# A change to a kernel

A Trainium2 kernel in Tile for eight cores. Each change is traced through the code before it is run; then its result is given, and at the end why.

## The inputs

From the reference program:

~~~python
kernel_name = 'mk_prb_d2_jaxref_r8_932597'
~~~

The reference program's inputs, by name, type and shape, before any split over the cores:

~~~text
L0_attn_x: bfloat16 [2, 1024, 512]
L0_attn_Wq: bfloat16 [512, 512]
L0_attn_bq: bfloat16 [512]
L0_attn_Wk: bfloat16 [512, 16]
L0_attn_bk: bfloat16 [16]
L0_attn_Wv: bfloat16 [512, 16]
L0_attn_bv: bfloat16 [16]
L0_attn_Wo: bfloat16 [512, 512]
L0_attn_bo: bfloat16 [512]
L0_ffn_w_gate_up: bfloat16 [2752, 512]
L0_ffn_w_down: bfloat16 [512, 1376]
L1_attn_Wq: bfloat16 [512, 512]
L1_attn_Wk: bfloat16 [512, 128]
L1_attn_Wv: bfloat16 [512, 128]
L1_attn_Wo: bfloat16 [512, 512]
L1_ffn_W_base: bfloat16 [512, 512]
L1_ffn_b_base: bfloat16 [512]
L1_ffn_W_router: bfloat16 [8, 512]
L1_ffn_lora_A: bfloat16 [8, 16, 512]
L1_ffn_lora_B: bfloat16 [8, 512, 16]
~~~

## The kernel

This version passes the check below. Parts that the changes do not touch are left out, as marked.

~~~python
import numpy as np
from concourse import bass, mybir
BF = mybir.dt.bfloat16
F32 = mybir.dt.float32
U32 = mybir.dt.uint32
ACT = mybir.ActivationFunctionType
OP = mybir.AluOpType
EPS = 1e-5
WGU = 4 * 344
WMI = 4 * 81
WDN = 12 * 64
WLB = 64
WTOT = WGU + WMI + WDN + WLB
OM = WGU
OD = WGU + WMI
OL = WGU + WMI + WDN
KV0 = 256 + 34
KV1 = 128 + 136
def input_shard_spec():
    s = ("core_a", "core_b", "hbm")
    return {
        "L0_ffn_w_gate_up": (s, None),
        "L0_ffn_w_down": (s, None),
        "L1_ffn_W_base": (s, None),
        "L1_ffn_W_router": (s, None),
        "L1_ffn_lora_A": (s, None, None),
        "L1_ffn_lora_B": (None, s, None),
    }
def _rope_tables():
    inv = 1.0 / 10000.0 ** (np.arange(0, 16, 2, dtype=np.float32) / np.float32(16))
    ang = np.arange(1024, dtype=np.float32)[:, None] * inv[None, :].astype(np.float32)
    cos, sin = np.cos(ang).astype(np.float32), np.sin(ang).astype(np.float32)
    r = np.arange(128)
    pair = (r % 16) // 2
    c = cos[:, pair].T
    s = sin[:, pair].T * np.where(r % 2 == 0, 1.0, -1.0)[:, None]
    both = np.stack([c, s]).astype(np.float32)
    return np.ascontiguousarray(both.reshape(2, 128, 8, 128).transpose(2, 1, 0, 3))
def _perm():
    p = np.zeros((128, 128), np.float32)
    r = np.arange(128)
    p[r, r ^ 1] = 1.0
    return p
def _fallback_tables():
    q = 128.0 * np.arange(8, dtype=np.float32)[:, None, None] + np.arange(128, dtype=np.float32)[None, :, None]
    rel = q - 128.0 * np.arange(8, dtype=np.float32)[None, None, :]
    return np.ascontiguousarray(rel), np.tile(np.arange(128, dtype=np.float32), (128, 1))
def _core_table():
    t = np.zeros((8, 128, 8), np.float32)
    r = np.arange(128)
    for pid in range(8):
        j = pid % 4
        for k in range(1, 4):
            t[pid, :, k - 1] = 1.0 if (j + k) % 4 > j else 0.0
            t[pid, :, k + 2] = 1.0 - t[pid, 0, k - 1]
        t[pid, :, 6] = (r // 16) % 2 == 0
        t[pid, :, 7] = (r // 16) % 2 == 1
    return t
def kernel(tc, ins, outs):
    nc = tc.nc
    out = outs[0]
    groups = [list(range(8))]
    x = ins["L0_attn_x"][:].rearrange("b n d -> (b n) d")
    from contextlib import ExitStack
    with ExitStack() as es:
        pool = es.enter_context(tc.sbuf_pool(name="main", bufs=1))
        work = es.enter_context(tc.sbuf_pool(name="work", bufs=2))
        ppool = es.enter_context(tc.sbuf_pool(name="probs", bufs=4))
        psS3 = es.enter_context(tc.psum_pool(name="psS3", bufs=1))
        psS2 = es.enter_context(tc.psum_pool(name="psS2", bufs=1))
        psA = es.enter_context(tc.psum_pool(name="psA", bufs=1))
        psM = es.enter_context(tc.psum_pool(name="psM", bufs=2))
        def T(name, shape, dt=BF):
            return pool.tile(list(shape), dt, name=name)
        rope_d = nc.inline_tensor(_rope_tables(), name="rope_tab")
        core_d = nc.inline_tensor(_core_table(), name="core_tab")
        perm_d = nc.inline_tensor(_perm(), name="perm_tab")
        every_kv0 = T("every_kv0", [128, 8, KV0])
        every_g0 = T("every_g0", [128, 8, 344])
        every_g1 = T("every_g1", [128, 8, 1032])
        every_d = T("every_d", [128, 8, WDN])
        every_m = T("every_m", [128, 8, WMI + WLB])
        every_kv1 = T("every_kv1", [128, 2, 8, KV1])
        every_yB = T("every_yB", [128, 8, 512])
        every_yA = [T("every_yA0", [128, 8, 256]), T("every_yA1", [128, 8, 258])]
        tile_d = nc.inline_tensor(_fallback_tables()[0], name="tile_tab")
        iota_d = nc.inline_tensor(_fallback_tables()[1], name="iota_tab")
        cc = es.enter_context(
            tc.collective(
                replica_groups=groups,
                shared_outs=[every_kv0[:], every_g0[:], every_g1[:], every_d[:], every_m[:], every_kv1[:], every_yB[:], every_yA[0][:], every_yA[1][:]],
                sems=10,
            )
        )
        sems = cc.sems
        def bcast(k, dst, src):
            cc.remote_dma_broadcast_einops(dst, src, remote_sem=sems[k], repeat="R p f -> S p R f")
            cc.wait_inc(sems[k], 16, acquire=[dst])
        ps = nc.sync.partition_id()
        offB = nc.sync.snap((ps + (ps & 4)) * 128)
        offA = nc.sync.snap(((ps & 4) * 2 + (7 - (ps & 3))) * 128)
        cB = nc.sync.snap(ps & 3)
        cA = nc.sync.snap(7 - (ps & 3))
        offs = [offB, offA]
        es.enter_context(tc.manual_schedule())
        inv = T("inv", [128, 256])
        nc.vector.memset(inv[:], 1.0 / 128.0)
        warm = T("warm", [128, 512])
        nc.vector.memset(warm[:], 0.5)
        wps = psS3.tile([128, 1536], F32, name="s3")
        for n in range(11):
            nc.tensor.matmul(wps[:, 512 * (n % 3) : 512 * (n % 3) + 512], lhsT=inv[:, 0:128], rhs=warm[:], start=True, stop=True)
        xs = [T("xB", [128, 512]), T("xA", [128, 512])]
        for c in range(2):
            nc.sync.dma_start(out=xs[c][:], in_=x[bass.ds(offs[c], 128), :])
        def ld(name, shape, src, eng=None, dt=BF):
            t = T(name, shape, dt)
            (eng or nc.sync).dma_start(out=t[:], in_=src)
            return t
        def row(name, src, n, eng=None):
            return ld(name, [128, n], src[:].unsqueeze(0).to_broadcast([128, n]), eng)
        wk = ld("wk", [128, 4, 16], ins["L0_attn_Wk"][:].rearrange("(k p) n -> p k n", p=128), nc.scalar)
        bk = row("bk", ins["L0_attn_bk"], 16, nc.scalar)
        ctab = T("ctab", [128, 8], F32)
        nc.sync.dma_start(out=ctab[:], in_=core_d[bass.ds(ps, 1), :, :].rearrange("o p f -> p (o f)"))
        wv = ld("wv", [128, 4, 16], ins["L0_attn_Wv"][:].rearrange("(k p) n -> p k n", p=128), nc.scalar)
        bv = row("bv", ins["L0_attn_bv"], 16, nc.scalar)
        st_gu = T("st_gu", [128, 3, 512])
        gu = ins["L0_ffn_w_gate_up"]
        nc.sync.dma_start(out=st_gu[:, 0:2, :], in_=gu[0:256, :].rearrange("(t p) n -> p t n", p=128))
        nc.sync.dma_start(out=st_gu[0:88, 2, :], in_=gu[256:344, :])
        wq = ld("wq", [128, 4, 512], ins["L0_attn_Wq"][:].rearrange("(k p) n -> p k n", p=128))
        bq = row("bq", ins["L0_attn_bq"], 512, nc.scalar)
        st_dn = ld("st_dn", [64, 1376], ins["L0_ffn_w_down"][:])
        st_m = T("st_m", [81, 512])
        nc.sync.dma_start(out=st_m[0:64, :], in_=ins["L1_ffn_W_base"][:])
        nc.sync.dma_start(out=st_m[64:80, :], in_=ins["L1_ffn_lora_A"][:].rearrange("e r d -> (e r) d"))
        nc.sync.dma_start(out=st_m[80:81, :], in_=ins["L1_ffn_W_router"][:])
        st_lb = ld("st_lb", [64, 8, 16], ins["L1_ffn_lora_B"][:].rearrange("e o r -> o e r"))
        bo = T("bo", [128, 512])
        wo0 = T("wo0", [128, 4, 512])
        wk1 = T("wk1", [128, 4, 128])
        wv1 = T("wv1", [128, 4, 128])
        rope = [T("ropeB", [128, 2, 128], F32), T("ropeA", [128, 2, 128], F32)]
        permf = T("permf", [128, 128], F32)
        wq1r = T("wq1r", [128, 4, 512])
        wo1 = T("wo1", [128, 4, 512])
        bb = T("bb", [128, 512])
        def late_loads():
            for t in (bo, wk1, wv1, permf):
                nc.gpsimd.tensor_copy(t[0:1, 0:1] if len(t.shape) == 2 else t[0:1, 0, 0:1], kvl0[0:1, 2, 0:1])
            for t in (rope[0], rope[1], wq1r, wo0, wo1):
                nc.gpsimd.tensor_copy(t[0:1, 0, 0:1], kvl0[0:1, 2, 0:1])
            for i in range(1, 4):
                nc.gpsimd.tensor_copy(wo0[0:1, i, 0:1], kvl0[0:1, 2, 0:1])
                nc.gpsimd.tensor_copy(wo1[32 * i : 32 * i + 1, 0, 0:1], kvl0[32 * i : 32 * i + 1, 2, 0:1])
            nc.gpsimd.tensor_copy(bb[0:1, 0:1], kvl0[0:1, 2, 0:1])
            nc.sync.dma_start(out=bo[:], in_=ins["L0_attn_bo"][:].unsqueeze(0).to_broadcast([128, 512]))
            wo0v = ins["L0_attn_Wo"][:].rearrange("(kb m a d) n -> a kb m d n", kb=2, m=8, a=2)
            for a in range(2):
                for kb in range(2):
                    nc.sync.dma_start(out=wo0[:, 2 * a + kb, :], in_=wo0v[a, kb])
            nc.sync.dma_start(out=wq1r[:], in_=ins["L1_attn_Wq"][:].rearrange("(k p) n -> p k n", p=128))
            nc.sync.dma_start(out=permf[:], in_=perm_d[:])
            nc.sync.dma_start(out=wk1[:], in_=ins["L1_attn_Wk"][:].rearrange("(k p) n -> p k n", p=128))
            nc.sync.dma_start(out=wv1[:], in_=ins["L1_attn_Wv"][:].rearrange("(k p) n -> p k n", p=128))
            for c, r in ((0, cB), (1, cA)):
                nc.sync.dma_start(out=rope[c][:], in_=rope_d[bass.ds(r, 1), :, :, :].rearrange("o p t n -> p (o t) n"))
            wo1v = ins["L1_attn_Wo"][:].rearrange("(i ph q) n -> i q ph n", i=4, ph=4)
            for i in range(4):
                nc.sync.dma_start(out=wo1[32 * i : 32 * i + 32, :, :], in_=wo1v[i])
            nc.sync.dma_start(out=bb[:], in_=ins["L1_ffn_b_base"][:].unsqueeze(0).to_broadcast([128, 512]))
        ident = T("ident", [128, 128])
        nc.gpsimd.memset(ident[:], 0.0)
        nc.gpsimd.affine_select(
            out=ident[:], in_=ident[:], pattern=[[-1, 128]], compare_op=OP.not_equal, fill=1.0, base=0, channel_multiplier=1
        )
        tri = T("tri", [128, 512])
        nc.gpsimd.memset(tri[:], 0.0)
        nc.gpsimd.affine_select(
            out=tri[:].rearrange("p (c n) -> p c n", n=128), in_=tri[:].rearrange("p (c n) -> p c n", n=128),
            pattern=[[0, 4], [1, 128]], compare_op=OP.is_ge, fill=-1.0e30, base=0, channel_multiplier=-1,
        )
        pv = nc.vector.partition_id()
        partner = [None] + [nc.vector.snap((pv & 4) + ((pv + t) & 3)) for t in range(1, 4)]
        isel = [None] + [nc.vector.snap(partner[t] + (8 - (((pv & 3) + t) & 4) * 2)) for t in range(1, 4)]
        qsel = [None] + [nc.vector.snap(1 - ((((pv & 3) + t) & 4) >> 2)) for t in range(1, 4)]
        early = T("early", [128, 16])
        for t in range(1, 4):
            nc.vector.memset(early[:, bass.ds(partner[t], 1)], 0.0)
        mhalf = T("mhalf", [128, 1], F32)
        nc.vector.memset(mhalf[:], -0.5)
        iota8 = T("iota8", [128, 8], F32)
        for e in range(8):
            nc.gpsimd.memset(iota8[:, e : e + 1], float(e))
        kvs0 = T("kvs0", [128, KV0])
        nc.vector.memset(kvs0[:, 256:290], 1.0)
        wkr = T("wkr", [128, 4, 128])
        bkr = T("bkr", [128, 128])
        kv1s = [T("kv1sB", [128, KV1]), T("kv1sA", [128, KV1])]
        for c in range(2):
            nc.gpsimd.memset(kv1s[c][:, 128:264], 1.0)
        def misc(shape, dt=F32):
            return psM.tile(shape, dt, name="misc")
        def ln_stats(src):
            st = work.tile([128, 6], F32, name="bnst")
            nc.vector.bn_stats(st[:], src)
            mv = work.tile([128, 2], F32, name="bnmv")
            nc.vector.bn_aggr(mv[:], st[:])
            ve = work.tile([128, 1], F32, name="bnve")
            nc.vector.tensor_scalar(out=ve[:], in0=mv[:, 1:2], scalar1=EPS, scalar2=None, op0=OP.add)
            rs = work.tile([128, 1], F32, name="bnrs")
            nc.gpsimd.tensor_tensor(out=rs[:], in0=ve[:], in1=mhalf[:], op=OP.pow)
            return mv, rs
        def ln_apply(src, mr):
            xn = work.tile([128, 512], BF, name="xn")
            nc.vector.tensor_scalar(
                out=xn[:], in0=src, scalar1=mr[0][:, 0:1], scalar2=mr[1][:, 0:1], op0=OP.subtract, op1=OP.mult
            )
            return xn
        def ln_T(xn, tp):
            for k in range(4):
                nc.tensor.transpose(tp[:, k, :], xn[:, 128 * k : 128 * k + 128], ident[:])
        xnT = T("xnT", [128, 4, 2, 128])
        Q0 = [T("Q0B", [128, 2, 4, 128]), T("Q0A", [128, 2, 4, 128])]
        kvp = psA.tile([128, 512], F32, name="acc")
        def k0():
            xa = [xnT[:, k].rearrange("p c n -> p (c n)") for k in range(4)]
            for k in range(4):
                nc.tensor.matmul(kvp[:, 0:256], lhsT=wkr[:, k], rhs=xa[k], start=(k == 0), stop=False)
            nc.tensor.matmul(kvp[:, 0:256], lhsT=bkr[:], rhs=inv[:], start=False, stop=True)
        def v0():
            for c in range(2):
                for k in range(4):
                    nc.tensor.matmul(
                        kvp[:, 256 + 16 * c : 272 + 16 * c], lhsT=xnT[:, k, c], rhs=wv[:, k], start=(k == 0), stop=False,
                        skip_group_check=True,
                    )
                nc.tensor.matmul(
                    kvp[:, 256 + 16 * c : 272 + 16 * c], lhsT=inv[:, 0:128], rhs=bv[:], start=False, stop=True, skip_group_check=True
                )
            nc.vector.tensor_copy(kvs0[:, 0:256], kvp[:, 0:256])
            nc.vector.tensor_copy(
                kvs0[:, 256:290].rearrange("p (c d) -> p c d", c=2)[:, :, 0:16], kvp[:, 256:288].rearrange("p (c d) -> p c d", c=2)
            )
        def q0_mm(c, qp, ct, o=0):
            for k in range(4):
                nc.tensor.matmul(qp[:, ct - o, :], lhsT=wq[:, k, 128 * ct : 128 * ct + 128], rhs=xnT[:, k, c], start=(k == 0), stop=False)
            nc.tensor.matmul(qp[:, ct - o, :], lhsT=bq[:, 128 * ct : 128 * ct + 128], rhs=inv[:, 0:128], start=False, stop=True)
        def q0_ev(c, qp):
            for a in range(2):
                nc.vector.tensor_scalar(
                    out=Q0[c][:, a], in0=qp[:], scalar1=ctab[:, 6 + a : 7 + a], scalar2=None, op0=OP.mult
                )
        nc.gpsimd.tensor_copy(wkr[:].rearrange("p k (r d) -> p k r d", d=16), wk[:].unsqueeze(2).to_broadcast([128, 4, 8, 16]))
        nc.gpsimd.tensor_copy(bkr[:].rearrange("p (r d) -> p r d", d=16), bk[:].unsqueeze(1).to_broadcast([128, 8, 16]))
        wsend = T("wsend", [128, 1376])
        wsendd = T("wsendd", [128, WDN])
        wsendm = T("wsendm", [128, WMI + WLB])
        nc.gpsimd.memset(wsendd[:], 0.0)
        gps = [psS3.tile([128, 688], BF, name="s3"), psS2.tile([128, 688], BF, name="s2")]
        def wt_gu(kk):
            tp = gps[kk][:].rearrange("p (a b) -> p a b", a=2)
            for kl in range(2):
                k = 2 * kk + kl
                for t, sz in ((0, 128), (1, 128), (2, 88)):
                    nc.tensor.transpose(
                        tp[:, kl, 128 * t : 128 * t + sz], st_gu[0:sz, t, 128 * k : 128 * k + 128], ident[0:sz, 0:sz]
                    )
            nc.scalar.activation(wsend[:, 688 * kk : 688 * kk + 688], gps[kk][:], ACT.Copy)
        def wt_m():
            tp = misc([128, 4, 82], BF)
            for k in range(4):
                nc.tensor.transpose(tp[:, k, 0:81], st_m[:, 128 * k : 128 * k + 128], ident[0:81, 0:81])
            nc.vector.tensor_copy(wsendm[:, 0:WMI].rearrange("p (k c) -> p k c", k=4), tp[:, :, 0:81])
        def wt_dn():
            box = {}
            def part(h):
                if h == 0:
                    box["tp"] = misc([128, 4, 3, 64], BF)
                tp = box["tp"]
                for r in (2 * h, 2 * h + 1):
                    for t, sz in ((0, 128), (1, 128), (2, 88)):
                        i0 = 344 * r + 128 * t
                        nc.tensor.transpose(tp[0:sz, r, t, :], st_dn[:, i0 : i0 + sz], ident[0:64, 0:64])
                if h == 1:
                    dst = wsendd[:].rearrange("p (r t c) -> p r t c", r=4, t=3)
                    nc.vector.tensor_scalar(out=dst[:, :, 0:2, :], in0=tp[:, :, 0:2, :], scalar1=0.5, scalar2=None, op0=OP.mult)
                    nc.vector.tensor_scalar(out=dst[0:88, :, 2, :], in0=tp[0:88, :, 2, :], scalar1=0.5, scalar2=None, op0=OP.mult)
                    bcast(8, every_d[:], wsendd[:])
            return [lambda: part(0), lambda: part(1)]
        def wt_lb():
            tp = misc([128, 64], BF)
            nc.tensor.transpose(tp[:], st_lb[:].rearrange("p e r -> p (e r)"), ident[0:64, 0:64])
            nc.vector.tensor_copy(wsendm[:, WMI : WMI + WLB], tp[:])
            bcast(9, every_m[:], wsendm[:])
        mrB = ln_stats(xs[0][:])
        mrA = ln_stats(xs[1][:])
        xnB = ln_apply(xs[0][:], mrB)
        xnA = ln_apply(xs[1][:], mrA)
        wt_gu(0)
        bcast(1, every_g0[:], wsend[:, 0:344])
        tps = [misc([128, 4, 128], BF) for _ in range(2)]
        ln_T(xnB, tps[0])
        nc.vector.tensor_copy(xnT[:, :, 0, :], tps[0][:])
        ln_T(xnA, tps[1])
        nc.vector.tensor_copy(xnT[:, :, 1, :], tps[1][:])
        wt_gu(1)
        k0()
        v0()
        bcast(0, every_kv0[:], kvs0[:])
        qpB = [misc([128, 2, 128]) for _ in range(2)]
        for ct in range(4):
            q0_mm(0, qpB[ct // 2], ct, 2 * (ct // 2))
        nc.scalar.activation(Q0[0][:, 0, 0:2], qpB[0][:], ACT.Copy, scale=ctab[:, 6:7])
        nc.vector.tensor_scalar(out=Q0[0][:, 0, 2:4], in0=qpB[1][:], scalar1=ctab[:, 6:7], scalar2=None, op0=OP.mult)
        for h in range(2):
            nc.vector.tensor_scalar(
                out=Q0[0][:, 1, 2 * h : 2 * h + 2], in0=qpB[h][:], scalar1=ctab[:, 7:8], scalar2=None, op0=OP.mult
            )
        bcast(7, every_g1[:], wsend[:, 344:1376])
        def gu_w(R, t, sz, k):
            if k == 0:
                return every_g0[:, R, 128 * t : 128 * t + sz]
            return every_g1[:, R, 344 * (k - 1) + 128 * t : 344 * (k - 1) + 128 * t + sz]
        def mi_w(k, c0, c1):
            return every_m[:, :, 81 * k + c0 : 81 * k + c1]
        hT = T("hT", [128, 12, 2, 128])
        def ffn_tile(idx):
            R, t = idx // 3, idx % 3
            sz = 88 if t == 2 else 128
            box = {}
            def mm(u):
                fp = misc([128, 256])
                for k in range(4):
                    nc.tensor.matmul(
                        fp[0:sz], lhsT=gu_w(R + 4 * u, t, sz, k), rhs=xnT[:, k].rearrange("p c n -> p (c n)"),
                        start=(k == 0), stop=(k == 3),
                    )
                return fp
            def p0():
                g = mm(0)
                th = work.tile([128, 256], F32, name="th")
                nc.scalar.activation(th[0:sz], g[0:sz], ACT.Tanh, scale=0.5)
                box["g"], box["th"] = g, th
            def p1():
                g, th = box["g"], box["th"]
                t1 = work.tile([128, 256], F32, name="t1")
                nc.vector.scalar_tensor_tensor(out=t1[0:sz], in0=th[0:sz], scalar=1.0, in1=g[0:sz], op0=OP.add, op1=OP.mult)
                u = mm(1)
                nc.vector.tensor_tensor(out=hT[0:sz, idx].rearrange("p c n -> p (c n)"), in0=t1[0:sz], in1=u[0:sz], op=OP.mult)
            return [p0, p1]
        okt = T("okt", [128, 12, 16], F32)
        nc.gpsimd.memset(okt[:], 1.0)
        nphase = [0]
        class Stream:
            def __init__(self):
                self.q = []
                self.cols = 0
                self.slot = 0
                self.lag = []
                self.fill = []
                self.ncap = 0
                self.warm = {}
                self.pre = None
            def cap(self):
                return 1536 if self.ncap % 2 == 0 else 1024
            def tile(self):
                if self.pre is None:
                    if self.cap() == 1536:
                        self.pre = psS3.tile([128, 1536], F32, name="s3")
                    else:
                        self.pre = psS2.tile([128, 1024], F32, name="s2")
                return self.pre
            def prewarm(self, k):
                t = self.tile()
                for _ in range(k):
                    nc.tensor.matmul(t[:, 0:512], lhsT=inv[:, 0:128], rhs=warm[:], start=True, stop=True)
            def add(self, u):
                self.q.append(u)
                self.cols += u["cols"]
                if self.cols >= self.cap():
                    self.emit()
            def emit(self):
                if not self.q:
                    return
                us, n, cap = self.q, self.cols, self.cap()
                self.q, self.cols = [], 0
                s = self.tile()
# ... lines 390 to 393 left out
                o = 0
                for u in us:
                    i = u["i"]
                    nc.tensor.matmul(
# ... lines 398 to 402 left out
                o = 0
                while o < len(us):
                    if us[o].get("mask"):
                        e = o
                        while e < len(us) and us[e].get("mask") and us[e]["o"] // 512 == us[o]["o"] // 512:
                            e += 1
                        a0, a1 = us[o]["o"], us[e - 1]["o"] + us[e - 1]["cols"]
                        nc.tensor.matmul(
                            s[:, a0:a1], lhsT=ident[:], rhs=tri[:, 0 : a1 - a0], start=False, stop=True, skip_group_check=True
# ... lines 412 to 415 left out
                p = ppool.tile([128, 1536], BF, name="p")
                nc.scalar.activation(p[:, 0:n], s[:, 0:n], ACT.Exp, scale=0.25)
                self.lag.append((us, p))
                if len(self.lag) > 2:
                    self.flush()
                self.run_fill()
                self.slot += 1
            def later(self, k, f):
                self.fill.append((self.slot + k, f))
            def run_fill(self):
                self.fill.sort(key=lambda e: e[0])
                while self.fill and self.fill[0][0] <= self.slot:
                    self.fill.pop(0)[1]()
            def flush(self):
                us, p = self.lag.pop(0)
                for u in us:
                    for acc, sec, v in u["av"]:
                        t = acc.get()
                        acc["left"] -= 1
                        for n in range(u["cols"] // 128):
                            nc.tensor.matmul(
                                t[:, sec + u["h"] + n, :], lhsT=p[:, u["o"] + 128 * n : u["o"] + 128 * n + 128], rhs=v(u["i"], u["a"]),
                                start=(acc["first"] and n == 0), stop=(acc["left"] == 0 and n == u["cols"] // 128 - 1),
                                skip_group_check=True,
                            )
                        acc["first"] = False
                    for acc, sec, v in u["av"]:
                        for (lft, fn) in list(acc["ends"]):
                            if acc["left"] <= lft:
                                acc["ends"].remove((lft, fn))
                                fn(acc.get())
            def drain(self):
                self.emit()
                while self.lag:
                    self.flush()
                    self.slot += 1
                    self.run_fill()
                while self.fill:
                    self.fill.pop(0)[1]()
        class Acc(dict):
            def __init__(self, left):
                super().__init__(left=left, first=True, ends=[], t=None)
            def get(self):
                if self["t"] is None:
                    self["t"] = psA.tile([128, 16, 17], F32, name="acc")
                return self["t"]
        st = Stream()
        def normalize(acc, dst, ni, ncol):
            nh = ni * ncol
            r = work.tile([128, 16], F32, name="rden")
            nc.vector.reciprocal(r[:, 0:nh], acc[:, :, 16])
            nc.vector.tensor_tensor(
                out=dst, in0=acc[:, :, 0:16].rearrange("p (i c) d -> p i c d", c=ncol),
                in1=r[:, 0:nh].rearrange("p (i c) -> p i c", c=ncol).unsqueeze(3).to_broadcast([128, ni, ncol, 16]), op=OP.mult,
            )
            nc.vector.tensor_tensor(out=okt[:, nphase[0], 0:nh], in0=acc[:, :, 16], in1=r[:, 0:nh], op=OP.max)
            nphase[0] += 1
        def acc_out(t):
            u = work.tile([128, 16, 17], F32, name="accS")
            nc.vector.tensor_copy(u[:], t[:])
            return u
        kvl0 = T("kvl0", [128, 3, KV0])
        def recv_kv0(t):
            nc.vector.tensor_copy(kvl0[:, t - 1, :], every_kv0[:, bass.ds(partner[t], 1), :].rearrange("p o f -> p (o f)"))
        o0 = [T("o0B", [128, 512]), T("o0A", [128, 512])]
        def phase0(c, a, on_end):
            acc = Acc(32)
            def end(t):
                if (c, a) != (1, 1):
                    t = acc_out(t)
                normalize(t, o0[c][:, 256 * a : 256 * a + 256].rearrange("p (c i d) -> p i c d", c=4, i=4), 4, 4)
                on_end(c, a)
            acc["ends"].append((0, end))
            for t in range(4):
                src = kvs0[:] if t == 0 else kvl0[:, t - 1]
                for cc_ in range(2):
                    for i in range(4):
                        st.add({
                            "i": i, "a": a, "cols": 512, "h": 4 * i,
                            "k": lambda src=src, cc_=cc_: src[:, 128 * cc_ : 128 * cc_ + 128],
                            "q": lambda: Q0[c][:, a].rearrange("p c n -> p (c n)"),
                            "av": [(acc, 0, lambda i, a, src=src, cc_=cc_: src[:, 256 + 17 * cc_ : 273 + 17 * cc_])],
                        })
            st.emit()
        xn1T = T("xn1T", [128, 4, 2, 128])
        x1 = [T("x1B", [128, 512], F32), T("x1A", [128, 512], F32)]
# ... lines 502 to 505 left out
        def prep_w1():
            nc.gpsimd.tensor_tensor(out=x1[0][:], in0=xs[0][:], in1=bo[:], op=OP.add)
            nc.gpsimd.tensor_copy(perm[:], permf[:])
            vq = wq1r[:].rearrange("p k (g c d) -> p k c g d", g=8, c=4)
            for k in range(4):
                for ct in range(4):
                    nc.gpsimd.tensor_copy(wq1[:, k, ct].rearrange("p (g d) -> p g d", g=8), vq[:, k, ct])
        def z_begin(c):
            zt[c] = misc([128, 512])
            if c == 1:
                nc.tensor.matmul(zt[c][:], lhsT=ident[:], rhs=xs[c][:], start=True, stop=False)
                nc.tensor.matmul(zt[c][:], lhsT=inv[:, 0:128], rhs=bo[:], start=False, stop=False)
        def z_down(c, k0_, k1_):
            for k in range(k0_, k1_):
                sz = 88 if k % 3 == 2 else 128
                nc.tensor.matmul(
                    zt[c][:], lhsT=hT[0:sz, k, c], rhs=every_d[0:sz, :, 64 * k : 64 * k + 64],
                    start=(c == 0 and k == 0), stop=False,
                )
        oTs = {}
        def z_T(c, a):
            tp = misc([128, 2, 128], BF)
            for k in range(2):
                nc.tensor.transpose(tp[:, k, :], o0[c][:, 256 * a + 128 * k : 256 * a + 128 * k + 128], ident[:])
            if (c, a) not in oTs:
                oTs[c, a] = T(f"oT{c}{a}", [128, 2, 128])
            nc.vector.tensor_copy(oTs[c, a][:], tp[:])
        def z_wo(c, a):
            for k in range(2):
                nc.tensor.matmul(zt[c][:], lhsT=oTs[c, a][:, k], rhs=wo0[:, 2 * a + k], start=False, stop=(a == 1 and k == 1))
        xn1 = {}
        mrs = {}
        def post0_ln0(c):
            if c == 0:
                nc.vector.tensor_tensor(out=x1[c][:], in0=zt[c][:], in1=x1[c][:], op=OP.add)
            mrs[c] = ln_stats(x1[c][:] if c == 0 else zt[c][:])
            if c == 1:
                nc.scalar.activation(x1[c][:], zt[c][:], ACT.Copy)
        def post0_ln1(c):
            xn1[c] = ln_apply(x1[c][:], mrs[c])
        def post0_T(c):
            tp = misc([128, 4, 128], BF)
            ln_T(xn1[c], tp)
            nc.vector.tensor_copy(xn1T[:, :, c, :], tp[:])
        def rope_begin(pa, c, n, name):
            ab = []
            for t in range(2):
                u = work.tile([128, n, 128], BF, name=f"rp{t}{name}")
                nc.vector.tensor_tensor(out=u[:], in0=pa, in1=rope[c][:, t : t + 1, :].to_broadcast([128, n, 128]), op=OP.mult)
                ab.append(u)
            return ab
        def rope_end(ab, rt):
            nc.tensor.matmul(rt, lhsT=ident[:], rhs=ab[0][:], start=True, stop=False, skip_group_check=True)
            nc.tensor.matmul(rt, lhsT=perm[:], rhs=ab[1][:], start=False, stop=True, skip_group_check=True)
            return rt
        bx = {}
        def post0_kv0(c):
            kp = misc([128, 2, 128])
            for k in range(4):
                nc.tensor.matmul(kp[:, 0, :], lhsT=wk1[:, k], rhs=xn1T[:, k, c], start=(k == 0), stop=(k == 3))
            for k in range(4):
                nc.tensor.matmul(kp[:, 1, :], lhsT=xn1T[:, k, c], rhs=wv1[:, k], start=(k == 0), stop=(k == 3))
            bx["k", c] = rope_begin(kp[:, 0:1, :], c, 1, "k"), kp[:, 0:1, :]
            nc.vector.tensor_copy(
                kv1s[c][:, 128:264].rearrange("p (g d) -> p g d", d=17)[:, :, 0:16], kp[:, 1].rearrange("p (g d) -> p g d", d=16)
            )
        def post0_kv1(c, send=True):
            rt = rope_end(*bx["k", c])
            if c == 1:
                nc.scalar.activation(kv1s[c][:, 0:128].unsqueeze(1), rt, ACT.Copy)
            else:
                nc.vector.tensor_copy(kv1s[c][:, 0:128].unsqueeze(1), rt)
            if send:
                bcast(2 + c, every_kv1[:, c], kv1s[c][:])
        def post0_q0(c, h):
            qp = psA.tile([128, 2, 128], F32, name="acc") if (c, h) == (1, 1) else misc([128, 2, 128])
            for cl in range(2):
                for k in range(4):
                    nc.tensor.matmul(qp[:, cl, :], lhsT=wq1[:, k, 2 * h + cl], rhs=xn1T[:, k, c], start=(k == 0), stop=(k == 3))
            bx["q", c, h] = rope_begin(qp[:], c, 2, f"q{h}"), qp[:]
        def post0_q1(c, h, act=False):
            rt = rope_end(*bx["q", c, h])
            for a in range(2):
                dst = Q1[:, c, a, 2 * h : 2 * h + 2]
                if act:
                    nc.scalar.activation(dst, rt, ACT.Copy, scale=ctab[:, 6 + a : 7 + a])
                else:
                    nc.vector.tensor_scalar(out=dst, in0=rt, scalar1=ctab[:, 6 + a : 7 + a], scalar2=None, op0=OP.mult)
        def post0_x1(c):
            nc.gpsimd.tensor_tensor(out=x1[c][:], in0=x1[c][:], in1=bb[:], op=OP.add)
        loraA = T("loraA", [128, 4, 8, 16])
        def prep_lora():
            for k in range(4):
                nc.gpsimd.tensor_copy(loraA[:, k], mi_w(k, 64, 80))
        def ffn1(c):
            bxf = {}
            def s0():
# ... lines 603 to 605 left out
                lg = work.tile([128, 8], F32, name="lg")
                nc.vector.tensor_copy(lg[:], lp[:])
                m8 = work.tile([128, 8], F32, name="m8")
                i8 = work.tile([128, 8], U32, name="i8")
                nc.vector.max_with_indices(m8[:], i8[:], lg[:])
                fi = work.tile([128, 2], F32, name="fi")
                nc.vector.tensor_copy(fi[:], i8[:, 0:2])
                dl = work.tile([128, 1], F32, name="dl")
                nc.vector.tensor_tensor(out=dl[:], in0=m8[:, 1:2], in1=m8[:, 0:1], op=OP.subtract)
                ee = work.tile([128, 1], F32, name="ee")
                nc.scalar.activation(ee[:], dl[:], ACT.Exp)
                bxf["fi"], bxf["ee"] = fi, ee
            def s1():
                fi, ee = bxf["fi"], bxf["ee"]
                den = work.tile([128, 1], F32, name="den")
                nc.vector.tensor_scalar(out=den[:], in0=ee[:], scalar1=1.0, scalar2=0.5, op0=OP.add, op1=OP.mult)
                w0 = work.tile([128, 1], F32, name="w0")
                nc.vector.reciprocal(w0[:], den[:])
                w1 = work.tile([128, 1], F32, name="w1")
                nc.vector.tensor_tensor(out=w1[:], in0=w0[:], in1=ee[:], op=OP.mult)
                s0_ = work.tile([128, 8], F32, name="s0")
                nc.vector.tensor_scalar(out=s0_[:], in0=iota8[:], scalar1=fi[:, 0:1], scalar2=w0[:, 0:1], op0=OP.is_equal, op1=OP.mult)
                s1_ = work.tile([128, 8], F32, name="s1")
                nc.vector.tensor_scalar(out=s1_[:], in0=iota8[:], scalar1=fi[:, 1:2], scalar2=w1[:, 0:1], op0=OP.is_equal, op1=OP.mult)
                we = work.tile([128, 8], BF, name="we")
                nc.vector.tensor_tensor(out=we[:], in0=s0_[:], in1=s1_[:], op=OP.add)
                wr = work.tile([128, 8, 16], BF, name="wr")
                nc.vector.tensor_copy(wr[:], we[:].unsqueeze(2).to_broadcast([128, 8, 16]))
                bxf["wr"] = wr
            def s2():
                hp = misc([128, 2, 128])
                nc.tensor.matmul(hp[:, 0, :], lhsT=bxf["wr"][:].rearrange("p e r -> p (e r)"), rhs=ident[:], start=True, stop=True)
                for k in range(4):
                    nc.tensor.matmul(hp[:, 1, :], lhsT=loraA[:, k].rearrange("p e r -> p (e r)"), rhs=xn1T[:, k, c], start=(k == 0), stop=(k == 3))
                wT = work.tile([128, 128], F32, name="wT")
                nc.vector.tensor_copy(wT[:], hp[:, 0, :])
                hs = work.tile([128, 128], BF, name="hs")
                nc.vector.tensor_tensor(out=hs[:], in0=hp[:, 1, :], in1=wT[:], op=OP.mult)
                bxf["hs"] = hs
            def s3(k0_, k1_):
                if k0_ == 0:
                    bxf["z"] = misc([128, 512])
                z = bxf["z"]
                for k in range(k0_, k1_):
                    nc.tensor.matmul(z[:], lhsT=xn1T[:, k, c], rhs=mi_w(k, 0, 64), start=(k == 0), stop=False)
                if k1_ == 4:
                    nc.tensor.matmul(z[:], lhsT=bxf["hs"][:], rhs=every_m[:, :, WMI : WMI + WLB], start=False, stop=True)
                    nc.vector.tensor_tensor(out=x1[c][:], in0=z[:], in1=x1[c][:], op=OP.add)
            return [s0, s1, s2, lambda: s3(0, 2), lambda: s3(2, 4)]
        KVP = T("KVP", [128, 3, KV1])
        KS = T("KS", [128, 3, 128])
        VS = T("VS", [128, 3, 2, 136])
        QS = T("QS", [128, 3, 2, 4, 128])
        ev1 = every_kv1[:].rearrange("p c r f -> p (c r) f")
        def recv_cross(t):
            src = every_kv1[:, 0][:, bass.ds(partner[t], 1), :].rearrange("p o f -> p (o f)")
            nc.vector.tensor_copy(KVP[:, t - 1], src)
        def recv_sel(t):
            src = ev1[:, bass.ds(isel[t], 1), :].rearrange("p o f -> p (o f)")
            nc.vector.tensor_copy(KS[:, t - 1], src[:, 0:128])
            for a in range(2):
                m = ctab[:, t - 1 : t] if a else ctab[:, t + 2 : t + 3]
                nc.vector.tensor_scalar(out=VS[:, t - 1, a], in0=src[:, 128:264], scalar1=m, scalar2=None, op0=OP.mult)
        def recv_q(t):
            nc.vector.tensor_copy(
                QS[:, t - 1].rearrange("p a c n -> p (a c n)"),
                Q1[:, bass.ds(qsel[t], 1)].rearrange("p o a c n -> p (o a c n)"),
            )
        def vg(t):
            return lambda i, a: t[:, 17 * (2 * i + a) : 17 * (2 * i + a) + 17]
# ... lines 676 to 678 left out
        def diagB(a):
            acc = Acc(4)
            acc["ends"].append((0, lambda t: nc.scalar.activation(pB[:, a], t[:], ACT.Copy)))
            for i in range(4):
                dq.append({
                    "i": i, "a": a, "cols": 512, "h": 4 * i, "mask": True,
                    "k": lambda: kv1s[0][:, 0:128], "q": lambda: Q1[:, 0, a].rearrange("p c n -> p (c n)"),
                    "av": [(acc, 0, vg(kv1s[0][:, 128:264]))],
                })
        def job(kind, t=0):
            if kind == "diagA":
                return kv1s[1][:, 0:128], Q1[:, 1], [(8, vg(kv1s[1][:, 128:264]))], True
            if kind == "own":
                return kv1s[0][:, 0:128], Q1[:, 1], [(8, vg(kv1s[0][:, 128:264]))], False
            if kind == "cross":
                return KVP[:, t - 1, 0:128], Q1[:, 1], [(8, vg(KVP[:, t - 1, 128:264]))], False
            return KS[:, t - 1], QS[:, t - 1], [(0, vg(VS[:, t - 1, 0])), (8, vg(VS[:, t - 1, 1]))], False
# ... lines 696 to 698 left out
        def flag_early():
            nc.vector.tensor_scalar(out=okf[:], in0=okt[:], scalar1=1.0e20, scalar2=None, op0=OP.is_le)
            nc.vector.tensor_reduce(out=ok9[:, 8:9], in_=okf[:], op=OP.min, axis=mybir.AxisListType.XY)
        def flag_late(dst):
            nc.vector.tensor_scalar(out=ok9[:, 0:8], in0=okt[:, 11, 0:8], scalar1=1.0e20, scalar2=None, op0=OP.is_le)
            nc.vector.tensor_reduce(out=okr[:], in_=ok9[:], op=OP.min, axis=mybir.AxisListType.X)
            nc.vector.tensor_copy(dst, okr[:].to_broadcast([128, 2]))
        def phase1(ph, order, on_end):
# ... lines 707 to 715 left out
            def finB(t):
                u = work.tile([128, 8, 17], F32, name="accB")
                nc.vector.tensor_tensor(
                    out=u[:].rearrange("p (i c) d -> p i c d", c=2), in0=t[:, 0:8].rearrange("p (i c) d -> p i c d", c=2),
                    in1=pB[:, a].rearrange("p (i c) d -> p i c d", c=4)[:, :, 2 * ch : 2 * ch + 2, :], op=OP.add,
                )
                normalize(u[:], o1[0][:, ph].rearrange("p (i c d) -> p i c d", i=4, c=2), 4, 2)
                if ph == 3:
                    flag_early()
                on_end(0, ph)
            def finA(t):
                normalize(t[:, 8:16], o1[1][:, ph].rearrange("p (i c d) -> p i c d", i=4, c=2), 4, 2)
                on_end(1, ph)
            if lastA == lastB:
                def fin(t):
                    t = acc_out(t)
                    finB(t)
                    finA(t)
# ... lines 734 to 736 left out
            for pr in range(0, len(jobs), 2):
                for i in range(4):
                    for ks, q, avs, diag in jobs[pr : pr + 2]:
                        st.add({
                            "i": i, "a": a, "cols": 256, "h": 2 * i, "mask": diag,
                            "k": lambda ks=ks: ks, "q": lambda q=q: q[:, a, 2 * ch : 2 * ch + 2].rearrange("p c n -> p (c n)"),
                            "av": [(acc, sec, v) for sec, v in avs],
                        })
            st.emit()
        o1T = [T("o1TB", [128, 4, 128]), T("o1TA", [128, 4, 128])]
        ov = out[:].rearrange("b (k p) n -> b k p n", p=128)
        def o1_T(c, ph):
            tp = misc([128, 128], BF)
            nc.tensor.transpose(tp[:], o1[c][:, ph], ident[:])
            nc.vector.tensor_copy(o1T[c][:, ph], tp[:])
        zl = [None, None]
        def z1_pre(c):
            zl[c] = misc([128, 512])
            for ph in range(3):
                nc.tensor.matmul(
                    zl[c][:], lhsT=o1T[c][:, ph], rhs=wo1[:, ph], start=(ph == 0), stop=False, skip_group_check=True,
                )
        def post1(c):
            z = zl[c]
            if c == 0:
                nc.tensor.matmul(z[:], lhsT=o1T[c][:, 3], rhs=wo1[:, 3], start=False, stop=True, skip_group_check=True)
                y = work.tile([128, 512], BF, name="yB")
                nc.vector.tensor_tensor(out=y[:], in0=z[:], in1=x1[c][:], op=OP.add)
                bcast(4, every_yB[:], y[:])
                for b in range(2):
# ... lines 767 to 771 left out
            for h in range(2):
                n0, n1 = 256 * h, 256 * h + 256
                y = work.tile([128, 258], BF, name="yA")
                nc.vector.tensor_tensor(out=y[:, 0:256], in0=z[:, n0:n1], in1=x1[c][:, n0:n1], op=OP.add)
                if h == 1:
                    flag_late(y[:, 256:258])
# ... lines 778 to 784 left out
        def any_bad():
            nc.vector.tensor_reduce(out=okr[:], in_=every_yA[1][:, :, 256], op=OP.min, axis=mybir.AxisListType.X)
            cnt = misc([1, 1])
            nc.tensor.matmul(cnt[:], lhsT=okr[:], rhs=mhalf[:], start=True, stop=True)
            nc.vector.tensor_scalar(out=badi[:], in0=cnt[:], scalar1=-63.75, scalar2=None, op0=OP.is_ge)
            return nc.values_load(badi[0:1, 0:1], min_val=0, max_val=1)
        def safe_head(i, q, kk, vv, mask, dst, first, last, flip):
            s = psS3.tile([128, 1536], F32, name="s3") if flip else psS2.tile([128, 1024], F32, name="s2")
# ... lines 793 to 797 left out
            mx = work.tile([128, 1], F32, name="bnve")
            nc.vector.tensor_reduce(out=mx[:], in_=s[:, 0:1024], op=OP.max, axis=mybir.AxisListType.X)
            nm = work.tile([128, 1], F32, name="bnrs")
            nc.vector.tensor_scalar(out=nm[:], in0=mx[:], scalar1=-0.25, scalar2=None, op0=OP.mult)
            p = ppool.tile([128, 1536], BF, name="p")
# ... lines 803 to 806 left out
            pt = ppool.tile([128, 1536], BF, name="p")
# ... lines 808 to 813 left out
        def safe_norm(t, dst, c0, c1):
            v = t[:].rearrange("p (i c) d -> p i c d", c=4)[:, :, c0:c1]
            n = c1 - c0
            r = work.tile([128, 16], F32, name="rden")
            rv = r[:, 0 : 4 * n].rearrange("p (i c) -> p i c", c=n)
            nc.vector.reciprocal(rv, v[:, :, :, 16])
            nc.vector.tensor_tensor(
                out=dst, in0=v[:, :, :, 0:16], in1=rv.unsqueeze(3).to_broadcast([128, 4, n, 16]), op=OP.mult
            )
        def rerun():
            sx = nc.dram_tensor("safe_x1", (16, 128, 512), F32)
            sn = nc.dram_tensor("safe_xn", (16, 128, 512), BF)
            sq = nc.dram_tensor("safe_q", (16, 128, 1024), BF)
            sk = nc.dram_tensor("safe_kv", (16, 128, KV1), BF)
            def row2(ap):
                return ap.rearrange("o p f -> p (o f)")
            kb0 = wsend[:, 0 : 4 * KV0].rearrange("p (t f) -> p t f", f=KV0)
            kb1 = hT[:].rearrange("p a b c -> p (a b c)")[:, 0 : 8 * KV1].rearrange("p (t f) -> p t f", f=KV1)
            mask = wsend[:, 0:1024]
            def tiles_of(r):
                return [r + (r & 4), (r & 4) * 2 + 7 - (r & 3)]
            with tc.For_i(0, 8, 1) as r:
                tl = tiles_of(r)
                rl = [r & 3, 7 - (r & 3)]
                for c in range(2):
                    nc.sync.dma_start(out=xs[c][:], in_=x[bass.ds(tl[c] * 128, 128), :])
                    nc.sync.dma_start(out=rope[c][:], in_=rope_d[bass.ds(rl[c], 1), :, :, :].rearrange("o p t n -> p (o t) n"))
                for c in range(2):
                    xn = ln_apply(xs[c][:], ln_stats(xs[c][:]))
                    tp = misc([128, 4, 128], BF)
                    ln_T(xn, tp)
                    nc.vector.tensor_copy(xnT[:, :, c, :], tp[:])
                nc.vector.tensor_copy(kb0, every_kv0[:, bass.ds(r & 4, 4), :])
                for c in range(2):
                    qp = misc([128, 4, 128])
                    for ct in range(4):
                        q0_mm(c, qp, ct)
                    q0_ev(c, qp)
                    for a in range(2):
                        t = psA.tile([128, 16, 17], F32, name="acc")
                        for h in range(16):
                            i, ct = h // 4, h % 4
                            safe_head(
                                i, Q0[c][:, a, ct], lambda b, i: kb0[32 * i : 32 * i + 32, 2 * b : 2 * b + 2, 0:256],
                                lambda m: kb0[:, m // 2, 256 + 17 * (m % 2) : 273 + 17 * (m % 2)],
                                None, t[:, h, :], h == 0, h == 15, h % 2,
                            )
                        safe_norm(t, o0[c][:, 256 * a : 256 * a + 256].rearrange("p (c i d) -> p i c d", c=4, i=4), 0, 4)
                for idx in range(12):
                    for f in ffn_tile(idx):
                        f()
                nc.gpsimd.tensor_tensor(out=x1[0][:], in0=xs[0][:], in1=bo[:], op=OP.add)
                for c in range(2):
                    z_begin(c)
                    z_down(c, 0, 12)
                    for a in range(2):
                        z_T(c, a)
                        z_wo(c, a)
                    post0_ln0(c)
                    post0_ln1(c)
                    post0_x1(c)
                    post0_T(c)
                    post0_kv0(c)
                    post0_kv1(c, False)
                    for h in range(2):
                        post0_q0(c, h)
                        post0_q1(c, h)
                    for d, v in (
                        (sx, x1[c][:]), (sn, xn1T[:, :, c]), (sq, Q1[:, c].rearrange("p a c n -> p (a c n)")), (sk, kv1s[c][:])
                    ):
                        dv = row2(d[bass.ds(tl[c], 1), :, :])
                        nc.sync.dma_start(out=dv.rearrange("p (k n) -> p k n", k=4) if d is sn else dv, in_=v)
            nc.sync.dma_start(out=permf[:], in_=iota_d[:])
            ob = out[:].rearrange("b n d -> (b n) d")
            with tc.For_i(0, 8, 1) as r:
                tl = tiles_of(r)
                rl = [r & 3, 7 - (r & 3)]
                nc.sync.dma_start(out=kb1, in_=sk[bass.ds((r & 4) * 2, 8), :, :].rearrange("t p f -> p t f"))
                for c in range(2):
                    nc.sync.dma_start(out=x1[c][:], in_=row2(sx[bass.ds(tl[c], 1), :, :]))
                    nc.sync.dma_start(out=xn1T[:, :, c], in_=row2(sn[bass.ds(tl[c], 1), :, :]).rearrange("p (k n) -> p k n", k=4))
                    nc.sync.dma_start(out=Q1[:, c].rearrange("p a c n -> p (a c n)"), in_=row2(sq[bass.ds(tl[c], 1), :, :]))
                for c in range(2):
                    rel = work.tile([128, 8], F32, name="lg")
                    nc.sync.dma_start(out=rel[:], in_=row2(tile_d[bass.ds(rl[c], 1), :, :]))
                    for m in range(8):
                        nc.vector.tensor_scalar(
                            out=mask[:, 128 * m : 128 * m + 128], in0=permf[:], scalar1=rel[:, m : m + 1], scalar2=-1.0e30,
                            op0=OP.is_gt, op1=OP.mult,
                        )
                    for a in range(2):
                        t = psA.tile([128, 16, 17], F32, name="acc")
                        for h in range(16):
                            i, ct = h // 4, h % 4
                            safe_head(
                                i, Q1[:, c, a, ct], lambda b, i: kb1[32 * i : 32 * i + 32, 4 * b : 4 * b + 4, 0:128],
                                lambda m, i=i, a=a: kb1[:, m, 128 + 17 * (2 * i + a) : 145 + 17 * (2 * i + a)],
                                mask, t[:, h, :], h == 0, h == 15, h % 2,
                            )
                        for ch in range(2):
                            safe_norm(t, o1[c][:, 2 * a + ch].rearrange("p (i c d) -> p i c d", i=4, c=2), 2 * ch, 2 * ch + 2)
                    for f in ffn1(c):
                        f()
                    for ph in range(4):
                        o1_T(c, ph)
                    z1_pre(c)
                    z = zl[c]
                    nc.tensor.matmul(z[:], lhsT=o1T[c][:, 3], rhs=wo1[:, 3], start=False, stop=True, skip_group_check=True)
                    y = work.tile([128, 512], BF, name="yB")
                    nc.vector.tensor_tensor(out=y[:], in0=z[:], in1=x1[c][:], op=OP.add)
                    nc.sync.dma_start(out=ob[bass.ds(tl[c] * 128, 128), :], in_=y[:])
        def at(n, f):
            st.fill.append((n, f))
        def seq(n, fs, step=1):
            for m, f in enumerate(fs):
                at(n + m * step, f)
        for t in range(1, 4):
            at(1, lambda t=t: recv_kv0(t))
        at(1, late_loads)
        qbox = {}
        def q0A(h):
            if h == 0:
                qbox["q"] = misc([128, 4, 128])
            q0_mm(1, qbox["q"], 2 * h)
            q0_mm(1, qbox["q"], 2 * h + 1)
            if h == 1:
                q0_ev(1, qbox["q"])
        at(2, lambda: q0A(0))
        at(3, lambda: q0A(1))
        seq(4, wt_dn() + [wt_m, wt_lb])
        F0 = 7
        for idx in range(12):
            seq(F0 + 2 * idx, ffn_tile(idx))
        at(14, prep_w1)
        at(26, prep_lora)
        Z0 = F0 + 24
        at(Z0 - 2, lambda: z_T(0, 0))
        at(Z0 - 1, lambda: z_T(0, 1))
        at(Z0, lambda: z_begin(0))
        for r in range(6):
            at(Z0 + r, lambda r=r: z_down(0, 2 * r, 2 * r + 2))
        at(Z0 + 5, lambda: z_wo(0, 0))
        at(Z0 + 6, lambda: z_wo(0, 1))
        at(Z0 + 6, lambda: post0_ln0(0))
        at(Z0 + 7, lambda: post0_ln1(0))
        at(Z0 + 7, lambda: post0_x1(0))
        at(Z0 + 9, lambda: post0_T(0))
        at(Z0 + 11, lambda: post0_kv0(0))
        at(Z0 + 12, lambda: post0_q0(0, 0))
        at(Z0 + 13, lambda: post0_kv1(0))
        at(Z0 + 14, lambda: post0_q1(0, 0))
        at(Z0 + 14, lambda: post0_q0(0, 1))
        at(Z0 + 16, lambda: post0_q1(0, 1))
        at(Z0 + 15, lambda: z_begin(1))
        for r in range(6):
            at(Z0 + 15 + r, lambda r=r: z_down(1, 2 * r, 2 * r + 2))
        at(Z0 + 17, lambda: z_T(1, 0))
        at(Z0 + 19, lambda: z_wo(1, 0))
        for t in range(1, 4):
            at(Z0 + 16 + t, lambda t=t: recv_cross(t))
        def on_end0(c, a):
            pass
        for n in (0, 1, 4, 5, 6):
            st.warm[n] = 2 - n % 2
        for n in (Z0 + 7, Z0 + 8, Z0 + 9, Z0 + 10):
            st.warm[n] = 2 - n % 2
        st.warm[Z0 + 13] = 1
        for c in range(2):
            for a in range(2):
                phase0(c, a, on_end0)
        diagB(0)
        diagB(1)
        for u in dq[0:3]:
            st.add(u)
        while st.lag[0][0][0]["av"][0][0] is not dq[0]["av"][0][0]:
            st.flush()
        for u in dq[3:5]:
            st.add(u)
        z_T(1, 1)
        z_wo(1, 1)
        for u in dq[5:8]:
            st.add(u)
        post0_ln0(1)
        st.flush()
        st.prewarm(4)
        post0_ln1(1)
        post0_T(1)
        post0_kv0(1)
        post0_q0(1, 0)
        st.flush()
        post0_q0(1, 1)
        post0_kv1(1)
        st.prewarm(1)
        post0_q1(1, 0, True)
        st.prewarm(1)
        post0_q1(1, 1)
        post0_x1(1)
        def on_end1(c, ph):
            def t0():
                o1_T(c, ph)
            def t1():
                if (c, ph) == (0, 2):
                    z1_pre(0)
                if ph == 3:
                    post1(c)
                    if c == 0:
                        z1_pre(1)
            if (c, ph) == (1, 3):
                while st.fill:
                    st.fill.pop(0)[1]()
                t0()
                t1()
            else:
                st.later(1, t0)
                st.later(2, t1)
        base = st.slot
        for t in range(1, 4):
            at(base, lambda t=t: recv_q(t))
        for t in range(1, 4):
            at(base + 2, lambda t=t: recv_sel(t))
        seq(base + 4, ffn1(0))
        seq(base + 10, ffn1(1))
        A1 = [("own",)] + [("cross", t) for t in (1, 2, 3)]
        V1 = [("var", t) for t in (1, 2, 3)]
        for n in range(base, base + 40):
            st.warm[n] = 1 + (n - base + st.ncap + 1) % 2
        for ph in range(3):
            phase1(ph, A1 + [("diagA",)] + V1, on_end1)
        phase1(3, V1 + A1 + [("diagA",)], on_end1)
        st.drain()
        with tc.If(any_bad() != 0):
            rerun()
~~~

## The check

Each version is built for the chip and then run in the instruction-level simulator with its race detector on. The run must end, and the outputs must be finite and agree with the reference within bounds. A version can fail by a data race, a semaphore race, a deadlock, NaN or inf, wrong values, a read of memory that it has not written, or a refusal by the build. The simulator fills memory that was never written with NaN and refuses most reads of bytes that still belong to an earlier tile. Tile gives a tile its slot at its first write; tiles of one tag take their slots in the order in which the code first writes them, while other ready work may be reordered; a deadlock over slots is found when the kernel is built.

## Change 1, to the kernel above

~~~diff
--- before.py
+++ after.py
@@ -207,10 +207,8 @@
             nc.vector.bn_stats(st[:], src)
             mv = work.tile([128, 2], F32, name="bnmv")
             nc.vector.bn_aggr(mv[:], st[:])
-            ve = work.tile([128, 1], F32, name="bnve")
-            nc.vector.tensor_scalar(out=ve[:], in0=mv[:, 1:2], scalar1=EPS, scalar2=None, op0=OP.add)
             rs = work.tile([128, 1], F32, name="bnrs")
-            nc.gpsimd.tensor_tensor(out=rs[:], in0=ve[:], in1=mhalf[:], op=OP.pow)
+            nc.gpsimd.tensor_scalar(out=rs[:], in0=mv[:, 1:2], scalar1=EPS, scalar2=-0.5, op0=OP.add, op1=OP.pow)
             return mv, rs
         def ln_apply(src, mr):
             xn = work.tile([128, 512], BF, name="xn")
@@ -990,18 +988,23 @@
         for u in dq[3:5]:
             st.add(u)
         z_T(1, 1)
+        st.flush()
         z_wo(1, 1)
+        us, p = st.lag.pop(0)
+        st.lag += [(us[:1], p), (us[1:], p)]
+        st.flush()
+        post0_ln0(1)
         for u in dq[5:8]:
             st.add(u)
-        post0_ln0(1)
+        st.prewarm(4)
         st.flush()
-        st.prewarm(4)
         post0_ln1(1)
         post0_T(1)
         post0_kv0(1)
         post0_q0(1, 0)
         st.flush()
         post0_q0(1, 1)
+        st.prewarm(1)
         post0_kv1(1)
         st.prewarm(1)
         post0_q1(1, 0, True)
~~~

### Trace

1. The hunks, in order.
 - `ln_stats`: `ve` (tag "bnve", pool work) goes away. The vector add and the gpsimd `tensor_tensor` pow become one `nc.gpsimd.tensor_scalar` reading `mv[:, 1:2]`, with immediates EPS and -0.5, writing `rs`.
 - Between phases: a `st.flush()` after `z_T(1, 1)`; after `z_wo(1, 1)` one lag entry is popped and put back as two entries sharing `p`; another flush; `post0_ln0(1)` moves ahead of the adds of dq[5:8].
 - `st.prewarm(4)` now precedes the flush, and one `st.prewarm(1)` is added before `post0_kv1(1)`.

2. Operand legality in hunk 1. `mv` is an SBUF tile of pool work, [128,2] F32, and `rs` is SBUF, so GpSimd touches no PSUM. The op pair add then pow takes two fp32 immediates, and pow was already run on GpSimd as a tensor op. The value is (var+EPS)^-0.5, as before. `mhalf` is still written by memset and still read in `any_bad`. "bnve" is now first written in `safe_head` as `mx`; with bufs=2 the tag loses only the ln users. `bn_aggr` on vector writes `mv`, and Tile derives the cross-engine wait from the tile access.

3. Lag state before hunk 2. One diag unit has cols 512, and emission happens when the sum reaches the cap of 1536 or 1024, by parity of ncap. Phase 0 has 4 phases of 32 units, each 16384 columns. Pairs of slots hold 5 units: 6 pairs give 30, then 2 units remain. If the phase starts at 1536, those remain under 3 and `st.emit()` sends them as a 2-unit tile: 13 slots, flipping parity. A phase starting at 1024 goes 2,3,...: 30 units in 12 slots, then 2 reach 1024 at once: 13 slots. Four phases give 52 slots, so ncap is even at dq, provided the omitted lines raise ncap once per emit. dq[0:3] then emits at 1536, and dq[3:5] at 1024, and dq[5:8] at 1536. This fits the code's own grouping.

4. Lag lengths. After dq[0:3] emits, the append makes 3 entries and one flush leaves 2: the last phase0 tile and D1 = dq[0:3]. The while loop flushes until lag[0] has dq[0]'s acc, leaving [D1]. dq[3:5] emits: lag [D1, D2], no flush. D2 holds dq[3] (a=0) and dq[4] (a=1).

5. New sequence. First `st.flush()` pops D1: acc0 left goes 4 to 1. `acc.get()` takes a psA "acc" tile. Then the pop takes D2 with us=(dq[3],dq[4]) and lag becomes [([dq3],p), ([dq4],p)]. `st.flush()` runs dq[3]: acc0 left 0, end copies to pB[:,0]. Lag is [([dq4],p)]. Unit offsets `u["o"]` stay in the dicts, so the p columns read are right.

6. Adds of dq[5:8] emit D3: lag [dq4, D3], length 2, no flush. Then `st.prewarm(4)`, then flush pops dq4: acc1 created, left 3. Later flush after `post0_q0(1, 0)` pops D3: acc1 left 0, pB[:,1] written. All units accounted once; both diagB accumulators end.

7. psA has bufs=1 and `post0_q0(1, 1)` takes an "acc" tile. In the new order: acc(1,1) of phase0, acc0, acc1, then the q0 tile after acc1's end. Is acc1 open when the q0 tile is first written? D3 is flushed before `post0_q0(1, 1)`, so its last reader, the pB copy, is already issued. No cycle there. The q0 tile's readers (rope_begin, then `rope_end` writing into it, then `post0_q1(1, 1)`) precede phase1's acc.

8. PSUM "misc", bufs=2. zt[1] is held from z_begin(1) to `post0_ln0(1)`'s activation. `z_T(1, 1)` takes the other slot; o0[1] second half comes from phase0's end, flushed by the while loop. Between `z_wo` and `post0_ln0(1)` only a flush runs, with no misc tile. Moving `post0_ln0(1)` earlier frees zt sooner. Does emit of dq[5:8] call run_fill items that allocate misc? Slots now sit near 54-55; Z0=31 and the last item is at Z0+20=51, so all ran, and the slot count is unchanged by explicit flush.

9. Prewarm and `self.pre`. Tile D3 was taken at 1536 and ncap goes to the next, 1024; the omitted lines presumably reset `pre`, as the old prewarm(4) after the same emit also required. `prewarm(4)` writes t[:,0:512] of the psS2 tile. That slot's former tile, D2's scores, was read by its Exp, issued before. Another prewarm(1) writes the same tile with start=True, stop=True, and the real score matmul follows on TensorE in issue order, overwriting with its own start flag (the left-out emit lines hold that flag).

10. DVE and ScalarE order. `post0_ln0(1)` stats now precede D3's Exp; the activation into x1[1] reads the finished zt, whose stop matmul was in `z_wo(1, 1)`. `post0_ln1(1)` reads x1[1] and mrs[1]. Between them, work "bnmv" and "bnrs" have no other user. The "p" tag has 4 bufs: the split shares one tile, with D1 released earlier; D2 and D3 live at most. No slot wait closes a loop.

11. Rounding shifts: mv+EPS in fp32 is unchanged. Weighing: the riskiest new access is the split lag entry reading `p` twice, closed by `u["o"]` kept per unit and by acc1's D3 flush before `post0_q0(1, 1)`. The remaining doubt is GpSimd accepting pow in a two-immediate `tensor_scalar`, on which the Trainium skill does not say. The forecast is a pass.

Verdict before the run: it passes the check (chance of passing: 85 in 100).

### Result

The version was refused by the build.

~~~text
AssertionError: tensor_scalar on nc.gpsimd: op0=add and op1=pow must each be one of bypass, add, subtract, mult, max, min, is_equal, is_gt, is_ge, is_le, is_lt, the Pool engine's TENSOR_SCALAR op set (neuron-cc: NCC_IXCG966 "Instruction engine check failed (Pool)"; a bit-vector op pair is a Vector-engine-only form there, NCC_IBIR766). not_equal and the bit-vector ops run on nc.vector.tensor_scalar; divide, pow, mod and abs_max on neither engine's tensor_scalar
~~~

## Trying a fix

The message refuses the new `nc.gpsimd.tensor_scalar` in `ln_stats`: its `op0=OP.add` is in the Pool engine's listed set, its `op1=OP.pow` is not, and the message excludes `pow` from `tensor_scalar` on both engines. Step 2 took the accepted `tensor_tensor` pow as cover for this other instruction; step 11 left it only as a doubt. The first call, for `mrB`, already reaches the line while the kernel is built. No other printed `tensor_scalar` runs on GpSimd or uses `pow`. A repair that keeps `pow` has to supply the power through `tensor_tensor`, whose exponent is the tile `mhalf`, in SBUF and set to -0.5. The add of EPS can stay on GpSimd and write `rs`, which the pow then updates in place. That keeps the Vector add and the tile `ve` out, as the change intended, while moving pow to Vector's `tensor_scalar` would be refused too.

~~~diff
--- before.py
+++ after.py
@@ -209,5 +209,6 @@
             nc.vector.bn_aggr(mv[:], st[:])
             rs = work.tile([128, 1], F32, name="bnrs")
-            nc.gpsimd.tensor_scalar(out=rs[:], in0=mv[:, 1:2], scalar1=EPS, scalar2=-0.5, op0=OP.add, op1=OP.pow)
+            nc.gpsimd.tensor_scalar(out=rs[:], in0=mv[:, 1:2], scalar1=EPS, scalar2=None, op0=OP.add)
+            nc.gpsimd.tensor_tensor(out=rs[:], in0=rs[:], in1=mhalf[:], op=OP.pow)
             return mv, rs
         def ln_apply(src, mr):
~~~

Add is in the accepted set, and the pow returns to the form that passed before. Both instructions cover the same 128 partitions, and Tile orders the second after the first through `rs`; no tile is added. The default second op should count as bypass. A fault in the regrouped flushes could still be hidden, but the recount gives three, two and three units, both `diagB` accumulators reach zero, and the second ends before `post0_q0(1, 1)` takes its slot. Chance of passing: 88 in 100.

The patched version passed the check.

The run confirms that `tensor_scalar` on GpSimd takes `OP.add` with no second op, and that the in-place `tensor_tensor` pow on `rs` passes; the patched version was not run on a chip. The patch cures the fault for the check and adds no order elsewhere. It gives up the fusion into one instruction and keeps `ve` and the Vector add out. The regrouped flushes and prewarms passed together with it. Restoring the Vector add and `ve` would be another place to mend.

## Why change 1 failed

The deciding rule comes from the build message: `op0` and `op1` of a `tensor_scalar` on GpSimd must each be in the op set that the Pool engine has for that instruction. Before the change the add of EPS ran on `nc.vector` and the power ran on GpSimd through `tensor_tensor`, with `mhalf` as its second tensor, so no `tensor_scalar` held `OP.pow`. The change put `OP.pow` into one as `op1`, and the set does not hold it.

On a chip. The build refuses this version, so no program exists and nothing reaches a chip.

The trace in hindsight. Step 2 went wrong: it carried legality from one instruction to another. Step 11 did name the right doubt, but left it open and still forecast a pass at 85.

The printed code held a hint, not a proof. Every other printed `tensor_scalar` uses add, subtract, mult or a comparison, and the one power went round by a memset `mhalf` and a separate vector add.

Recounting steps 3 to 8 gives the same figures: 13 slots per phase 0 pass, 52 in all, `left` of 4, 1, 0 for the first accumulator and 4, 3, 0 for the second. The grouping, in these steps and in the try, rests on left-out lines of `emit` that are taken to raise `ncap` once per emit. The patched version keeps the rewritten tail and passes, so those edits were not the cause, and the run showed no second fault.

To carry over. When a change puts an operation into a `tensor_scalar`, alone or fused with another, check `op0` and `op1` each against the op set of that instruction on that engine; use of the same op in `tensor_tensor` there is no evidence for it.
